# Reordering the hand-over from the first to the second graph-attention layer on all compute engines

A Trainium2 kernel in raw Bass, reviewed for correctness before it was run.

## The reference

~~~python
import numpy as np
import jax
import jax.numpy as jnp
def _softmax(x, axis=-1):
    return jax.nn.softmax(x, axis=axis)
def _gelu(x):
    return jax.nn.gelu(x, approximate=True)
def _silu(x):
    return jax.nn.silu(x)
def _sigmoid(x):
    return jax.nn.sigmoid(x)
def _layernorm(x, axis=-1, eps=1e-05):
    m = jnp.mean(x, axis=axis, keepdims=True)
    v = jnp.var(x, axis=axis, keepdims=True)
    return (x - m) / jnp.sqrt(v + eps)
def _scatter_add(tgt, idx, src, axis=0):
    return tgt.at[idx].add(src)
def _segment_sum(src, seg, n):
    return jax.ops.segment_sum(src, seg, n)
kernel_name = 'mk_adj_seq_d2_adj_r2_edc3fb'
def setup_inputs(seed: int=0):
    np.random.seed(seed)
    _w = jnp.asarray
    def _rec_inputs():
        import jax
        import jax.numpy as jnp
        _gk = jax.random.key(seed)
        x = -0.0002928 + 1 * jax.random.normal(jax.random.fold_in(_gk, 1), (64, 128, 256), jnp.float32)
        _a = jax.random.bernoulli(jax.random.fold_in(_gk, 2), 0.015625, (64, 128, 128))
        _a = jnp.logical_or(_a, jnp.swapaxes(_a, -1, -2))
        _a = jnp.logical_or(_a, jnp.eye(128, dtype=bool))
        _af = _a.astype(jnp.float32)
        adj = _af
        return (x, adj)
    x, adj = _rec_inputs()
    def _L0_gnn_setup():
        import jax, jax.numpy as jnp
        import numpy as np
        import math
        D_MODEL = 256
        NHEAD = 8
        HEAD_DIM = D_MODEL // NHEAD
        LN_EPS = 1e-05
        def _layernorm(x, g, b):
            mu = jnp.mean(x, axis=-1, keepdims=True)
            var = jnp.mean(jnp.square(x - mu), axis=-1, keepdims=True)
            return (x - mu) * jax.lax.rsqrt(var + LN_EPS) * g + b
        key = jax.random.key(seed)
        ks = jax.random.split(key, 12)
        B, N, D = (4, 1024, D_MODEL)
        s = 1.0 / math.sqrt(D)
        inp = {'hidden': jax.random.normal(ks[0], (B, N, D), jnp.float32), 'adjacency': (jax.random.uniform(ks[1], (B, N, N)) > 0.98).astype(jnp.float32), 'Wq': jax.random.normal(ks[2], (D, D), jnp.float32) * s, 'bq': jnp.zeros((D,), jnp.float32), 'Wk': jax.random.normal(ks[3], (D, D), jnp.float32) * s, 'bk': jnp.zeros((D,), jnp.float32), 'Wv': jax.random.normal(ks[4], (D, D), jnp.float32) * s, 'bv': jnp.zeros((D,), jnp.float32), 'Wo': jax.random.normal(ks[5], (D, D), jnp.float32) * s, 'bo': jnp.zeros((D,), jnp.float32), 'g1': jnp.ones((D,), jnp.float32), 'b1': jnp.zeros((D,), jnp.float32), 'g2': jnp.ones((D,), jnp.float32), 'b2': jnp.zeros((D,), jnp.float32), 'Wf1': jax.random.normal(ks[6], (D, 4 * D), jnp.float32) * s, 'bf1': jnp.zeros((4 * D,), jnp.float32), 'Wf2': jax.random.normal(ks[7], (4 * D, D), jnp.float32) * (1.0 / math.sqrt(4 * D)), 'bf2': jnp.zeros((D,), jnp.float32)}
        return inp
    _L0_gnn_all = _L0_gnn_setup()
    _L0_gnn_in = {k: v for k, v in _L0_gnn_all.items() if k in ('Wq', 'bq', 'Wk', 'bk', 'Wv', 'bv', 'Wo', 'bo', 'g1', 'b1', 'g2', 'b2', 'Wf1', 'bf1', 'Wf2', 'bf2')}
    del _L0_gnn_all
    def _L1_gnn_setup():
        import jax, jax.numpy as jnp
        import numpy as np
        EPS = 1e-06
        ALPHA = 0.2
        def layer_norm(x, g, b):
            mu = jnp.mean(x, axis=-1, keepdims=True)
            var = jnp.mean(jnp.square(x - mu), axis=-1, keepdims=True)
            return (x - mu) * jax.lax.rsqrt(var + EPS) * g + b
        def graph_attention(x, bias, W, a_src, a_dst):
            B, N, D = x.shape
            H, Dh = a_src.shape
            h = jnp.einsum('bnd,dhk->bhnk', x, W.reshape(D, H, Dh))
            s = jnp.einsum('bhnk,hk->bhn', h, a_src)
            t = jnp.einsum('bhnk,hk->bhn', h, a_dst)
            e = jax.nn.leaky_relu(s[:, :, :, None] + t[:, :, None, :], ALPHA)
            e = e + bias[:, None, :, :]
            attn = jax.nn.softmax(e, axis=-1)
            out = jnp.einsum('bhij,bhjk->bhik', attn, h)
            return out.transpose(0, 2, 1, 3).reshape(B, N, H * Dh)
        key = jax.random.key(seed)
        ks = jax.random.split(key, 8)
        B, N, D, H = (2, 1024, 256, 8)
        Dh = D // H
        sc = 1.0 / np.sqrt(D)
        return {'x': jax.random.normal(ks[0], (B, N, D), jnp.float32), 'bias': jax.random.normal(ks[1], (B, N, N), jnp.float32), 'W1': jax.random.normal(ks[2], (D, D), jnp.float32) * sc, 'a_src1': jax.random.normal(ks[3], (H, Dh), jnp.float32) * sc, 'a_dst1': jax.random.normal(ks[4], (H, Dh), jnp.float32) * sc, 'g1': jnp.ones((D,), jnp.float32), 'b1': jnp.zeros((D,), jnp.float32), 'W2': jax.random.normal(ks[5], (D, D), jnp.float32) * sc, 'a_src2': jax.random.normal(ks[6], (1, D), jnp.float32) * sc, 'a_dst2': jax.random.normal(ks[7], (1, D), jnp.float32) * sc, 'g2': jnp.ones((D,), jnp.float32), 'b2': jnp.zeros((D,), jnp.float32)}
    _L1_gnn_all = _L1_gnn_setup()
    _L1_gnn_in = {k: v for k, v in _L1_gnn_all.items() if k in ('W1', 'a_src1', 'a_dst1', 'g1', 'b1', 'W2', 'a_src2', 'a_dst2', 'g2', 'b2')}
    del _L1_gnn_all
    return {'x': x, 'adj': adj, 'L0_gnn_Wq': _L0_gnn_in['Wq'], 'L0_gnn_bq': _L0_gnn_in['bq'], 'L0_gnn_Wk': _L0_gnn_in['Wk'], 'L0_gnn_bk': _L0_gnn_in['bk'], 'L0_gnn_Wv': _L0_gnn_in['Wv'], 'L0_gnn_bv': _L0_gnn_in['bv'], 'L0_gnn_Wo': _L0_gnn_in['Wo'], 'L0_gnn_bo': _L0_gnn_in['bo'], 'L0_gnn_g1': _L0_gnn_in['g1'], 'L0_gnn_b1': _L0_gnn_in['b1'], 'L0_gnn_g2': _L0_gnn_in['g2'], 'L0_gnn_b2': _L0_gnn_in['b2'], 'L0_gnn_Wf1': _L0_gnn_in['Wf1'], 'L0_gnn_bf1': _L0_gnn_in['bf1'], 'L0_gnn_Wf2': _L0_gnn_in['Wf2'], 'L0_gnn_bf2': _L0_gnn_in['bf2'], 'L1_gnn_W1': _L1_gnn_in['W1'], 'L1_gnn_a_src1': _L1_gnn_in['a_src1'], 'L1_gnn_a_dst1': _L1_gnn_in['a_dst1'], 'L1_gnn_g1': _L1_gnn_in['g1'], 'L1_gnn_b1': _L1_gnn_in['b1'], 'L1_gnn_W2': _L1_gnn_in['W2'], 'L1_gnn_a_src2': _L1_gnn_in['a_src2'], 'L1_gnn_a_dst2': _L1_gnn_in['a_dst2'], 'L1_gnn_g2': _L1_gnn_in['g2'], 'L1_gnn_b2': _L1_gnn_in['b2']}
def reference(x, adj, L0_gnn_Wq, L0_gnn_bq, L0_gnn_Wk, L0_gnn_bk, L0_gnn_Wv, L0_gnn_bv, L0_gnn_Wo, L0_gnn_bo, L0_gnn_g1, L0_gnn_b1, L0_gnn_g2, L0_gnn_b2, L0_gnn_Wf1, L0_gnn_bf1, L0_gnn_Wf2, L0_gnn_bf2, L1_gnn_W1, L1_gnn_a_src1, L1_gnn_a_dst1, L1_gnn_g1, L1_gnn_b1, L1_gnn_W2, L1_gnn_a_src2, L1_gnn_a_dst2, L1_gnn_g2, L1_gnn_b2):
    import jax
    import jax.numpy as jnp
    def _L0_gnn_ref(hidden, adjacency, Wq, bq, Wk, bk, Wv, bv, Wo, bo, g1, b1, g2, b2, Wf1, bf1, Wf2, bf2):
        import jax, jax.numpy as jnp
        import numpy as np
        import math
        D_MODEL = 256
        NHEAD = 8
        HEAD_DIM = D_MODEL // NHEAD
        LN_EPS = 1e-05
        def _layernorm(x, g, b):
            mu = jnp.mean(x, axis=-1, keepdims=True)
            var = jnp.mean(jnp.square(x - mu), axis=-1, keepdims=True)
            return (x - mu) * jax.lax.rsqrt(var + LN_EPS) * g + b
        B, N, D = hidden.shape
        H, Hd = (NHEAD, HEAD_DIM)
        normed = _layernorm(hidden, g1, b1)
        q = (normed @ Wq + bq).reshape(B, N, H, Hd).transpose(0, 2, 1, 3)
        k = (normed @ Wk + bk).reshape(B, N, H, Hd).transpose(0, 2, 1, 3)
        v = (normed @ Wv + bv).reshape(B, N, H, Hd).transpose(0, 2, 1, 3)
        logits = jnp.einsum('bhnd,bhmd->bhnm', q, k) / math.sqrt(Hd)
        adj = adjacency[:, None, :, :]
        logits = logits + (2.0 * adj - 1.0)
        weights = jax.nn.softmax(logits, axis=-1)
        weights = weights * (0.25 + 0.75 * adj)
        weights = weights / jnp.maximum(weights.sum(axis=-1, keepdims=True), 1e-06)
        attended = jnp.einsum('bhnm,bhmd->bhnd', weights, v)
        attended = attended.transpose(0, 2, 1, 3).reshape(B, N, D)
        hidden = hidden + attended @ Wo + bo
        h2 = _layernorm(hidden, g2, b2)
        ff = jax.nn.gelu(h2 @ Wf1 + bf1, approximate=False) @ Wf2 + bf2
        return hidden + ff
    def _L1_gnn_ref(x, bias, W1, a_src1, a_dst1, g1, b1, W2, a_src2, a_dst2, g2, b2):
        import jax, jax.numpy as jnp
        import numpy as np
        EPS = 1e-06
        ALPHA = 0.2
        def layer_norm(x, g, b):
            mu = jnp.mean(x, axis=-1, keepdims=True)
            var = jnp.mean(jnp.square(x - mu), axis=-1, keepdims=True)
            return (x - mu) * jax.lax.rsqrt(var + EPS) * g + b
        def graph_attention(x, bias, W, a_src, a_dst):
            B, N, D = x.shape
            H, Dh = a_src.shape
            h = jnp.einsum('bnd,dhk->bhnk', x, W.reshape(D, H, Dh))
            s = jnp.einsum('bhnk,hk->bhn', h, a_src)
            t = jnp.einsum('bhnk,hk->bhn', h, a_dst)
            e = jax.nn.leaky_relu(s[:, :, :, None] + t[:, :, None, :], ALPHA)
            e = e + bias[:, None, :, :]
            attn = jax.nn.softmax(e, axis=-1)
            out = jnp.einsum('bhij,bhjk->bhik', attn, h)
            return out.transpose(0, 2, 1, 3).reshape(B, N, H * Dh)
        attn_in = layer_norm(x, g1, b1)
        attn = graph_attention(attn_in, bias, W1, a_src1, a_dst1) + x
        attn_in2 = layer_norm(attn, g2, b2)
        out = graph_attention(attn_in2, bias, W2, a_src2, a_dst2) + attn
        return out
    x = _L0_gnn_ref(x, adj, L0_gnn_Wq, L0_gnn_bq, L0_gnn_Wk, L0_gnn_bk, L0_gnn_Wv, L0_gnn_bv, L0_gnn_Wo, L0_gnn_bo, L0_gnn_g1, L0_gnn_b1, L0_gnn_g2, L0_gnn_b2, L0_gnn_Wf1, L0_gnn_bf1, L0_gnn_Wf2, L0_gnn_bf2)
    x = _L1_gnn_ref(x, adj, L1_gnn_W1, L1_gnn_a_src1, L1_gnn_a_dst1, L1_gnn_g1, L1_gnn_b1, L1_gnn_W2, L1_gnn_a_src2, L1_gnn_a_dst2, L1_gnn_g2, L1_gnn_b2)
    return x
_drawn_inputs = setup_inputs
def setup_inputs(seed=0):
    import zlib
    import numpy as np
    out = dict(_drawn_inputs(seed))
    spreads = {'L0_gnn_bq': (0.0, 0.304),
     'L0_gnn_bk': (0.0, 0.8),
     'L0_gnn_bv': (0.0, 0.1),
     'L0_gnn_bo': (0.0, 0.1),
     'L0_gnn_g1': (1.0, 0.2),
     'L0_gnn_b1': (0.0, 0.1),
     'L0_gnn_g2': (1.0, 0.2),
     'L0_gnn_b2': (0.0, 0.1),
     'L0_gnn_bf1': (0.0, 0.1),
     'L0_gnn_bf2': (0.0, 0.1),
     'L1_gnn_g1': (1.0, 0.2),
     'L1_gnn_b1': (0.0, 0.1),
     'L1_gnn_g2': (1.0, 0.2),
     'L1_gnn_b2': (0.0, 0.1)}
    factors = {'L1_gnn_a_src1': 5.222, 'L1_gnn_a_src2': 3.045}
    for name, (base, spread) in spreads.items():
        noise = np.random.default_rng([zlib.crc32(name.encode()), seed]).standard_normal(out[name].shape)
        drawn = base * np.exp(spread * noise) if base else spread * noise
        out[name] = jnp.asarray(drawn.astype(out[name].dtype))
    for name, factor in factors.items():
        out[name] = (out[name] * factor).astype(out[name].dtype)
    return out
~~~

## The kernel before

This version passed the check below.

Parts that the change does not touch are left out, as marked.

~~~python
from contextlib import ExitStack
import concourse.bass as bass
from concourse import mybir
F32 = mybir.dt.float32
F32R = mybir.dt.float32r
ALU = mybir.AluOpType
ACT = mybir.ActivationFunctionType
AX = mybir.AxisListType.X
P = 128
D = 256
KT = D // P
G = 4
W4 = G * P
H = 8
HD = D // H
HA = HD + 1
FF = 4 * D
FT = FF // P
LOGIT_SCALE = HD ** -0.5
LOG_3_4 = -0.2876820724517809
ROW_LIMIT = 4.6e28
HEAD_GROUPS = ((0, 3), (3, 3), (6, 2))
FACTOR_SHIFT = 40.0
RATIO_LIMIT = 5.5e34
FACTOR_LIMIT = 6.4e17
# ... lines 26 to 29 left out
def build(nc, x, adj, wq, bq, wk, bk, wv, bv, wo, bo, g1, b1, g2, b2, wf1, bf1, wf2, bf2,
          w1, as1, ad1, lg1, lb1, w2, as2, ad2, lg2, lb2, out):
    NG = x.shape[0]
    NC = NG // G
    assert x.shape[1:] == (P, D) and NC >= 4 and NC % 2 == 0
    adj_kept = nc.dram_tensor("adj_kept", [NC, P, G * P], F32, kind="Internal").ap()
    ctx = ExitStack()
    with ctx:
        def sb(name, shape, dt=F32):
            return ctx.enter_context(nc.sbuf_tensor(name, shape, dt))
        def sem(name):
            return ctx.enter_context(nc.semaphore(name))
# ... lines 42 to 78 left out
        REGION = 60 * 1024
# ... lines 80 to 156 left out
        CA, CB, CC, CD = 0, NC, 2 * NC, 3 * NC
        BK = ctx.enter_context(nc.psum_tensor("BK", [P, 8, 512], F32))
        F = [BK[:, 6, :], BK[:, 7, :]]
        LE = BK[:, 0:4, :].rearrange("p r (q n) -> p r q n", n=P)
        O_ps = BK[:, 4, 0:H * HA].rearrange("p (h c) -> p h c", c=HA)
        ROWS_PS = F[1]
# ... lines 163 to 206 left out
        C_START, Y_START = 1, 16
        EPS = {CA: eps_l0, CB: eps_l0, CC: eps_l1, CD: eps_l1}
        def nm_count(c, first):
            return c if first == CA else c - (CC - NC)
        def xs(i, g):
# ... lines 212 to 222 left out
        def by_graph(t):
            return t.rearrange("p (g a n) -> p g a n", g=G, a=4)
        def looped(eng, step, n=NC, tail=2):
            for i in range(2):
                step(i, 0, i)
# ... lines 228 to 239 left out
        def _(dve):
            def stats(c, i, g):
                dve.bn_stats(st[:, g, :], xs(i, g)).then_inc(ln_st, 1)
            def aggr(c):
                for g in range(G):
                    dve.bn_aggr(mv[:, g, :], st[:, g, :]).then_inc(ln_mv, 1)
            def normalise(c, i, graphs=range(G)):
                dve.wait_ge(ln_rs, c + 1)
                wait_for(dve, ln_t, c * KT)
                for g in graphs:
                    dve.tensor_scalar(xn[:, g, :], xs(i, g), mv[:, g, 0:1], rstd[:, g:g + 1],
                                      ALU.subtract, ALU.mult).then_inc(ln_xn, 1)
            def ln_lo(c):
                for kt in range(KT):
                    dve.wait_ge(ln_xh, c * KT + kt + 1)
                    dve.tensor_tensor(xl[:, kt, :], F[kt][:], xh[:, kt, :].bitcast(F32), ALU.subtract).then_inc(ln_xl, 1)
            def block_turn(c):
                dve.wait_ge(ln_xn, (c + 1) * G)
                wait_for(dve, ln_ld, (c - CB - 1) * 256)
                if c == CB + 1:
# ... lines 260 to 302 left out
            for g in range(G):
                if g == 2:
                    dve.wait_ge(x_in[0], 16)
                stats(0, 0, g)
            dve.wait_ge(ln_st, G)
            aggr(0)
            dve.wait_ge(rows_turned, 1)
# ... lines 310 to 332 left out
            def setup_biases():
                dve.wait_ge(w_late, 16 * (len(later_cols) + 2))
                dve.wait_ge(setup_pe, 3)
                done(dve.tensor_tensor(bo_bc[:], BK[:, 5, 0:D], bo_bc[:], ALU.add))
# ... lines 337 to 454 left out
            def a_step(i, half, par):
                first, tail = (isinstance(i, int) and i == n for n in (0, NC))
                for pp in range(2):
# ... lines 458 to 484 left out
                    if tail and pp == 0:
                        dve.wait_ge(ln_mv, (CB + 1) * G)
                        for g in (0, 1):
                            stats(CB + 1, 1, g)
# ... lines 489 to 493 left out
                    if pp == 0 and not tail:
                        a_stats(i, half, par, (2, 3))
                        dve.wait_ge(ln_st, (i + CA + 2) * G)
                    if back:
                        a_resid(*((i - 2, 2) if pp == 0 else (i - 1, 0)), s - 2)
                    if tail and pp == 0:
                        for g in (2, 3):
                            stats(CB + 1, 1, g)
                        dve.wait_ge(ln_st, (CB + 2) * G)
                        aggr(CB + 1)
                    if pp == 0 and not tail:
# ... lines 505 to 531 left out
            def b_step(i, half, par):
                final = isinstance(i, int) and i == NC - 1
                c = CC if final else i + CB + 2
                for f in range(5 if i == 0 else 0, FT):
                    if f == 1 and i != NC - 2:
                        dve.wait_ge(ln_st, (c + 1) * G)
                    if f == 6 and i == 0:
                        dve.wait_ge(ln_st, (CB + 3) * G)
                    gelu_lo(i, f)
                    if f == 0:
# ... lines 542 to 556 left out
                    if final and f == 5:
                        dve.wait_ge(b_x, 3 * G)
                        dve.wait_ge(ln_mv, (CC + 1) * G)
                        for g in range(G):
                            stats(CC + 1, 1, g)
                    if final and f == 6:
                        dve.wait_ge(ln_st, (CC + 2) * G)
                        dve.wait_ge(ln_xn, (CC + 1) * G)
                        aggr(CC + 1)
                    if final and f == 7:
                        dve.wait_ge(ln_mv, (CC + 2) * G)
                        for g in range(G):
                            stats(CC + 2, 2, g)
# ... lines 570 to 610 left out
            def far_stats(i):
                c = i + CC + 3
                wraps = isinstance(i, int) and i >= NC - 3
                nxt = i + 3 - NC if wraps else i + 3
                dve.wait_ge(ln_mv, c * G)
                if wraps:
                    dve.wait_ge(c_x, C_START + (nxt + 1) * G)
                for g in range(G):
                    stats(c, nxt, g)
# ... lines 620 to 623 left out
            def c_scale(i, h):
# ... lines 625 to 627 left out
                dve.scalar_tensor_tensor(out=pp[h][:].rearrange("p g n -> p (g n)"), in0=BK[:, h % 4, :], scalar=1.0,
                                         in1=gt_all[:, bass.ds(i * W4, W4)], op0=ALU.max, op1=ALU.mult).then_inc(c_pp, 1)
            def c_recip(i, par):
                dve.wait_ge(c_ev, i * len(HEAD_GROUPS) + len(HEAD_GROUPS))
                wait_for(dve, c_att, i * G + C_START)
                dve.reciprocal(crec[:], o_sb[par][:].rearrange("p g (h c) -> p g h c", c=HA)[:, :, :, HD]).then_inc(c_rec, 1)
            def d_bias(i, par):
# ... lines 635 to 642 left out
            def d_scale(i, par):
# ... lines 644 to 646 left out
                for g in range(G):
                    dve.scalar_tensor_tensor(out=pp[0][:, g, :], in0=BK[:, 4 * par + g, 0:P], scalar=f_col[:, g:g + 1], in1=gts(i, g),
                                             op0=ALU.max, op1=ALU.mult).then_inc(d_pp, 1)
            def d_norms(i, half, par, first, last):
                if first == 0:
                    dve.wait_ge(y_out[par], half * 16 + Y_START)
                dve.wait_ge(d_o, i * G + last + 1)
                dve.reciprocal(crec[:, first:last + 1, 0:1], BK[:, 4 * par + first:4 * par + last + 1, D:D + 1]).then_inc(d_rec, 1)
                dve.wait_ge(d_rec, i * 3 + min(first, 2) + 1)
                for g in range(first, last + 1):
                    dve.wait_ge(d_xb, i * G + g + 1)
                    dve.scalar_tensor_tensor(out=y_sb[par][:, g, :], in0=BK[:, 4 * par + g, 0:D], scalar=crec[:, g, 0:1],
                                             in1=xs(i, g), op0=ALU.mult, op1=ALU.add).then_inc(d_y, 1)
            def d_lo(i, par, kt):
                dve.wait_ge(ln_xh, (i + CD) * KT + kt + 1)
                dve.tensor_tensor(xld[par][:, kt, :], ln_bank(i, par, kt), xhd[par][:, kt, :].bitcast(F32), ALU.subtract).then_inc(ln_xl, 1)
            def c1_step(i, half, par):
                back = not (isinstance(i, int) and i == 0)
                if back:
# ... lines 666 to 671 left out
                if back:
                    c_scale(i - 1, 2)
                    c_scale(i - 1, 3)
                dve.wait_ge(ln_st, (i + CC + 3) * G)
                dve.wait_ge(ln_nm, nm_count(i + CC + 1, CC))
                if back:
                    row_shifts(i)
# ... lines 679 to 682 left out
                    c_scale(i - 1, 4)
                    c_scale(i - 1, 5)
                if back:
                    row_limits(i, par)
                if back:
                    c_scale(i - 1, 6)
                    c_scale(i - 1, 7)
                lo_part(i + 1, 1 - par)
                dve.wait_ge(c_bq, i + 1)
                hb_out(i, par, 0)
                far_stats(i)
            chunks(dve, b_step)
            dve.wait_ge(b_x, NG)
            looped(dve, c1_step, tail=4)
            last = (NC - 1) % 2
            hb_out(NC - 1, last, 1)
            for h in range(4):
                c_scale(NC - 1, h)
            c_recip(NC - 2, 1 - last)
            for h in range(4, H):
                c_scale(NC - 1, h)
            d_lo(1, 1, 0)
            d_lo(1, 1, 1)
            c_recip(NC - 1, last)
            def c2_step(i, half, par):
                at = i if isinstance(i, int) else 2
                back, old = at >= 1, at >= 2
                more, ahead, far = (not (isinstance(i, int) and i >= NC - n) for n in (1, 2, 3))
                older = (i - 2, half - 1, par)
                prev = (i - 1, half - (1 - par), 1 - par)
                if ahead:
                    dve.wait_ge(ln_nm, nm_count(i + CD + 1, CD))
                    dve.wait_ge(ln_st, (i + CD + 3) * G)
                if old:
                    d_norms(*older, 2, 3)
                if ahead:
                    aggr(i + CD + 2)
                if far:
                    dve.wait_ge(ln_mv, (i + CD + 3) * G)
                    stats(i + CD + 3, i + 3, 0)
                    stats(i + CD + 3, i + 3, 1)
                if back:
                    d_scale(i - 1, 1 - par)
                if far:
                    stats(i + CD + 3, i + 3, 2)
                    stats(i + CD + 3, i + 3, 3)
                d_bias(i, par)
                if back:
                    d_norms(*prev, 0, 0)
                if more and at >= 1:
                    d_lo(i + 1, 1 - par, 0)
                if i == 0:
                    d_cap(i)
                if back:
                    d_norms(*prev, 1, 1)
                if more and at >= 1:
                    d_lo(i + 1, 1 - par, 1)
            chunks(dve, c2_step)
            d_cap(NC - 1)
            d_norms(NC - 2, NC // 2 - 1, 0, 2, 3)
            d_scale(NC - 1, 1)
            d_norms(NC - 1, NC // 2 - 1, 1, 0, 0)
            d_norms(NC - 1, NC // 2 - 1, 1, 1, 1)
            d_norms(NC - 1, NC // 2 - 1, 1, 2, 3)
        @block.sync
        def _(sp):
            def gate(sem, value):
                if isinstance(value, int) and value <= 0:
                    return
                sp.wait_ge(sem, value)
                sp.sem_inc(sp_gates, 1)
            def kp(w):
                return w.rearrange("(k p) n -> p k n", p=P)
            def load_adj(i, par):
                blocks = adj[bass.ds(i * G, G)].rearrange("g (r p) (c n) -> c p g r n", p=32, n=32)
# ... lines 758 to 763 left out
            def load_a(i, half, par):
# ... lines 765 to 778 left out
                if isinstance(i, int) and i == 1:
                    sp.wait_ge(w_cols, 16 * len(first_cols))
                    for w, name in ((wf1, "wf1"), (wf2, "wf2")):
                        sp.dma_start(stage[name][:], kp(w)).then_inc(w_ff, 16)
# ... lines 783 to 785 left out
                    for vec, at in later_cols:
                        n = vec.shape[0] // P
                        sp.dma_start(col_rows[1][at:at + n, :], vec.rearrange("(k p) -> k p", p=P)).then_inc(w_late, 16)
            def a_step(i, half, par):
                if not (isinstance(i, int) and i == NC - 1):
# ... lines 791 to 802 left out
            def load_c(i, par, first):
                gate(c_gt, i - 1)
                sp.dma_start(adj_in[par][:].rearrange("p g n -> p (g n)"),
                             adj_kept[bass.ds(i, 1)].rearrange("o p n -> p (o n)")).then_inc(adj_ld[par], 16)
            def c1_step(i, half, par):
                if not (isinstance(i, int) and i == NC - 1):
                    load_c(i + 1, 1 - par, CC)
# ... lines 810 to 836 left out
            sp.wait_ge(y_out[0], Y_START + 16 * (NC // 2))
            sp.wait_ge(y_out[1], Y_START + 16 * (NC // 2))
        @block.gpsimd
        def _(pool):
            pool.sem_inc(c_att, C_START)
            pool.sem_inc(c_x, C_START)
            pool.memset(ident[:], 0.0).then_inc(s_ident, 1)
            pool.memset(neg_half[:], -0.5).then_inc(s_ident, 1)
            pool.memset(eps_l0[:], 1e-5).then_inc(s_ident, 1)
            pool.memset(eps_l1[:], 1e-6).then_inc(s_ident, 1)
            pool.memset(zero_g[:], 0.0).then_inc(s_ident, 1)
            pool.wait_ge(s_ident, 5)
            pool.affine_select(out=ident[:], in_=ident[:], compare_op=ALU.not_equal, fill=1.0, base=0,
                               pattern=[[-1, P]], channel_multiplier=1).then_inc(s_ident, 1)
            for r in range(2):
                pool.memset(v_sb[r][:], 1.0).then_inc(s_clear, 1)
            def add_bias(i, first, bias, signal):
                for g in range(G):
                    if first == CD and g == 2 and i > 1:
                        pool_cap(i - 1)
                    pool.wait_ge(ln_xn, (i + first) * G + G)
                    pool.tensor_tensor(xs(i, g), xs(i, g), bias[:], ALU.add).then_inc(signal, 1)
            def pool_cap(i):
                pool.wait_ge(d_ex, i * 3 + 1)
                pool.tensor_scalar(b_row[:], b_row[:], ROW_LIMIT, None, ALU.min).then_inc(d_cp, 1)
            def setup_gain(name, gain_at):
                w = stage[name]
                pool.wait_ge(setup_dve, setup_at["late"])
                pool.tensor_tensor(scaled[name][:], w[:],
                                   cols[:, gain_at:gain_at + KT].unsqueeze(2).to_broadcast([P, KT, w.shape[2]]),
                                   ALU.mult).then_inc(setup_pool, 1)
            def setup_lo(name, from_stage, hi_step):
                hi, lo = whl[name]
                n_out = stage[name].shape[2]
                pool.wait_ge(setup_act, hi_step)
                pool.tensor_tensor(lo[:, :, 0:n_out], (stage if from_stage else scaled)[name][:],
                                   hi[:, :, 0:n_out].bitcast(F32), ALU.subtract).then_inc(setup_pool, 1)
            def rstd_of(c, eps):
                pool.wait_ge(ln_mv, c * G + G)
                pool.tensor_tensor(ve[:], mv[:, :, 1], eps[:], ALU.add).then_inc(ln_ve, 1)
                pool.wait_ge(ln_ve, c + 1)
                pool.tensor_tensor(rstd[:], ve[:], neg_half[:], ALU.pow).then_inc(ln_rs, 1)
            def neg_mean_of(c, first):
                pool.wait_ge(ln_rs, c + 1)
                pool.tensor_tensor(ve[:], mv[:, :, 0], rstd[:], ALU.mult).then_inc(ln_mr, 1)
                pool.wait_ge(ln_mr, nm_count(c, first))
                pool.tensor_tensor(neg_mr[:], zero_g[:], ve[:], ALU.subtract).then_inc(ln_nm, 1)
                pool.wait_ge(ln_nm, nm_count(c, first))
            rstd_of(0, EPS[CA])
            for first, last in ((CA, NC - 1), (CB, NC - 1), (CC, NC - 1), (CD, NC - 1)):
                def norms(i, half, par, first=first):
                    final = isinstance(i, int) and i == NC - 1
                    if first == CC:
                        add_bias(i, CC, c1_bc, c_xb)
                        if not (isinstance(i, int) and i < 2):
                            residual_share(i - 2, par)
                    if first == CB:
                        add_bias(i, CB, bf2_bc, b_xb)
                    if first == CA and not (isinstance(i, int) and i == 0):
                        add_bias(i, CA, bo_bc, a_xb)
                    if first == CD:
                        add_bias(i, CD, c2_bc, d_xb)
                        if not (isinstance(i, int) and i >= NC - 2):
                            pool.wait_ge(ln_xn, (i + CD + 2) * G)
                            rstd_of(i + CD + 2, EPS[CD])
                            neg_mean_of(i + CD + 2, CD)
                    elif first == CC:
                        pool.wait_ge(ln_xn, (i + CC + 2) * G)
                        rstd_of(i + CC + 2, EPS[CC])
                        neg_mean_of(i + CC + 2, CC)
                    elif first == CB:
                        for c in (() if i == NC - 2 else (CC,) if i == NC - 1 else (i + CB + 2,)):
                            pool.wait_ge(ln_xn, c * G)
                            rstd_of(c, EPS[CC if c == CC else CB])
                    else:
                        pool.wait_ge(ln_xn, (i + first + 1) * G)
                        rstd_of(i + first + 1, EPS[first + NC] if final else EPS[first])
                        neg_mean_of(i + first + 1, first)
# ... lines 915 to 931 left out
                def residual_share(i, par):
                    for g in range(G):
                        pool.wait_ge(c_rec, i + 1)
                        wait_for(pool, c_x, i * G + C_START)
                        pool.tensor_tensor(atc[:, g, :].rearrange("p (h d) -> p h d", d=HD),
                                           o_sb[par][:, g, :].rearrange("p (h c) -> p h c", c=HA)[:, :, 0:HD],
                                           crec[:, g, :].unsqueeze(2).to_broadcast([P, H, HD]), ALU.mult).then_inc(c_att, 1)
                def residual_sum(i):
                    for g in range(G):
                        pool.wait_ge(c_xb, i * G + g + 1)
                        pool.wait_ge(c_att, i * G + g + 1 + C_START)
                        pool.tensor_tensor(xs(i, g), atc[:, g, :], xs(i, g), ALU.add).then_inc(c_x, 1)
                if first == CB:
                    pool.wait_ge(ln_xn, (CB + 1) * G)
                    rstd_of(CB + 1, EPS[CB])
                if first == CC:
                    pool.wait_ge(setup_dve, setup_at["all"])
                    pool.wait_ge(ln_xn, (CC + 1) * G)
                    rstd_of(CC + 1, EPS[CC])
                    neg_mean_of(CC + 1, CC)
                    pool.wait_ge(b_gl, NC * FT)
                    pool.wait_ge(ln_ld, (NC - 1) * 256)
                    pool.memset(sd[:], 0.0).then_inc(d_clear, 1)
                    for r in range(2):
                        pool.memset(hc[r][:, :, D:D + 1], 1.0).then_inc(d_clear, 1)
                (looped if first == CC else chunks)(pool, norms)
                if first == CC:
                    residual_share(NC - 2, NC % 2)
                    residual_sum(NC - 2)
                    residual_share(NC - 1, (NC - 1) % 2)
                    residual_sum(NC - 1)
        @block.scalar
        def _(act):
            act.wait_ge(rows_clear, 1)
            for vec, at in first_cols:
                n = vec.shape[0] // P
                act.dma_start(col_rows[0][at:at + n, :], vec.rearrange("(k p) -> k p", p=P)).then_inc(w_cols, 16)
            act.wait_ge(s_ident, 6)
            act.activation(warm[:], zero_g[:], ACT.Exp)
            def weight_hi(name, landed):
                act.wait_ge(setup_dve, setup_at["cols"])
                act.wait_ge(landed, 16)
                for kt in range(KT):
                    act.activation(whl[name][0][:, kt, :], stage[name][:, kt, :], ACT.Copy, scale=cols[:, 8 + kt:9 + kt]).then_inc(w_hi, 1)
            def setup_hi(name, from_stage, after_pool):
                act.wait_ge(setup_pool, after_pool)
                act.wait_ge(w_ff, 32)
                act.activation(whl[name][0][:, :, 0:stage[name].shape[2]], (stage if from_stage else scaled)[name][:],
# ... lines 980 to 1010 left out
            def a_att_copy(s):
                act.wait_ge(a_at, s + 1)
                wait_for(act, a_wo, s)
                act.activation(att_t[:], AT_ps, ACT.Copy).then_inc(a_ac, 1)
            def normalise(i, first, graphs):
                if isinstance(i, int) and i == NC - 1:
                    if first == CD:
# ... lines 1018 to 1021 left out
                c = i + first + 1
                act.wait_ge(ln_nm, nm_count(c, first))
                act.wait_ge(ln_t, c * KT)
                for g in graphs:
                    act.activation(xn[:, g, :], xs(nxt, g), ACT.Identity, scale=rstd[:, g:g + 1],
                                   bias=neg_mr[:, g:g + 1]).then_inc(ln_xn, 1)
            def a_step(i, half, par):
                first, tail = (isinstance(i, int) and i == n for n in (0, NC))
# ... lines 1030 to 1115 left out
            def gt_out(i, half, par):
                act.wait_ge(adj_ld[par], NC // 2 * 64 + (half + 1) * 16)
                act.activation(gt_all[:, bass.ds(i * W4, W4)], adj_in[par][:].rearrange("p g n -> p (g n)"), ACT.Exp).then_inc(c_gt, 1)
            def c1_step(i, half, par):
                back = not (isinstance(i, int) and i == 0)
                if back:
# ... lines 1122 to 1159 left out
            def d_hi(i, par, kt):
                act.wait_ge(ln_t, (i + CD) * KT + kt + 1)
                act.activation(xhd[par][:, kt, :], ln_bank(i, par, kt), ACT.Copy).then_inc(ln_xh, 1)
            def d_h_out(i, par, g):
# ... lines 1164 to 1169 left out
            def d_exps(i, par):
                for n, (dst, at, scale) in enumerate(((b_row, 0, 0.8), (e_row, P, 1.0), (f_row, P, 0.2))):
                    act.wait_ge(d_tb, i + 1)
                    wait_for(act, d_ft, i)
                    act.activation(dst[:], T_ps[par][:, at:at + P], ACT.Exp, bias=turn_bias[:, n:n + 1], scale=scale).then_inc(d_ex, 1)
            def d_f_out(i, par):
                act.wait_ge(d_ft, i + 1)
                wait_for(act, d_pp, i * G)
                act.activation(f_col[:], FC_ps[par], ACT.Copy).then_inc(d_fc, 1)
            def bq_out(i, par):
                act.wait_ge(r_t, i + 1)
                wait_for(act, c_o, (i - 1) * H)
                row = ROWS_PS[:].rearrange("p (g c) -> p g c", c=P)[:, :, 8:8 + H]
                act.activation(bq_sb[par][:], row, ACT.Copy).then_inc(c_bq, 1)
                act.activation(hb_view(par)[:, :, :, HD], row, ACT.Copy).then_inc(c_one, 1)
            def c_out_copy(i, par, k):
                first, heads = HEAD_GROUPS[k]
                if k == 0:
                    wait_for(act, c_att, (i - 1) * G + C_START)
                act.wait_ge(c_o, i * H + first + heads)
                act.activation(o_sb[par][:, :, first * HA:(first + heads) * HA],
                               BK[:, 4 + (par + k) % 2, 0:G * heads * HA].rearrange("p (g c) -> p g c", g=G), ACT.Copy).then_inc(c_ev, 1)
            chunks(act, b_step)
            looped(act, c1_step)
            last = (NC - 1) % 2
            c_out_copy(NC - 2, 1 - last, 1)
            c_out_copy(NC - 2, 1 - last, 2)
            normalise(0, CD, range(G))
            c_out_copy(NC - 1, last, 0)
            d_hi(1, 1, 0)
            d_hi(1, 1, 1)
            c_out_copy(NC - 1, last, 1)
            c_out_copy(NC - 1, last, 2)
            act.wait_ge(d_clear, 3)
            def c2_step(i, half, par):
                back = not (isinstance(i, int) and i == 0)
                more = back and not (isinstance(i, int) and i == NC - 1)
                if back:
                    normalise(i, CD, (0, 1))
                d_h_out(i, par, 0)
                if back:
                    normalise(i, CD, (2,))
                d_h_out(i, par, 1)
                d_columns(i, par, 0)
                if back:
                    d_f_out(i - 1, 1 - par)
                    normalise(i, CD, (3,))
                d_h_out(i, par, 2)
                d_columns(i, par, 1)
                d_h_out(i, par, 3)
# ... lines 1220 to 1226 left out
        def _(pe):
            def three(dst, w_hi, w_lo, m_hi, m_lo, start, stop):
                pe.matmul(dst, w_hi, m_hi, start=start, stop=False)
                pe.matmul(dst, w_hi, m_lo, start=False, stop=False)
                return pe.matmul(dst, w_lo, m_hi, start=False, stop=stop)
            def wide(dst, name, at):
                hi, lo = whl[name]
                for kt in range(KT):
# ... lines 1235 to 1244 left out
            def ln_turn(c, banks=F):
                pe.wait_ge(ln_xn, c * G + G)
                for kt in range(KT):
                    for g in range(G):
# ... lines 1249 to 1484 left out
            def c1_turn(i):
                wait_for(pe, c_pp, (i - 2) * H + 6)
                ln_turn(i + CC, [BK[:, kt, :] for kt in range(KT)])
            def d_ln_turn(i, par, kt):
                pe.wait_ge(ln_xn, (i + CD) * G + G)
                pe.wait_ge(ln_xl, (i + CD) * KT)
                for g in range(G):
                    r = pe.transpose(ln_bank(i, par, kt)[:, g * P:(g + 1) * P], xn[:, g, kt * P:(kt + 1) * P], ident[:])
# ... lines 1493 to 1499 left out
            def row_turn(i, par):
# ... lines 1501 to 1503 left out
                r.then_inc(r_t, 1)
            def ratios(i, par, t):
                pe.wait_ge(r_inv[t], i + 1)
                wait_for(pe, c_pp, i * H + 4 * t)
                for g in range(G):
                    n = slice(g * P, (g + 1) * P)
# ... lines 1510 to 1512 left out
                m.then_inc(r_q, 1)
            def c_av(i, par, h):
                k = h // 3
                first, heads = HEAD_GROUPS[k]
                pe.wait_ge(c_pp, i * H + h + 1)
                if h == 0:
                    pe.wait_ge(c_hb, i * 2 + 2)
                    pe.wait_ge(c_one, i + 1)
                if h == first:
                    wait_for(pe, c_ev, i * len(HEAD_GROUPS) + (k - 1))
                for g in range(G):
                    at = (g * heads + h - first) * HA
# ... lines 1525 to 1530 left out
            def c_h_out(g, par):
                r = tall(F[g // 2][:, (g % 2) * D:(g % 2 + 1) * D], "w1", g, g % 2 == 0, par)
                if g % 2 == 1:
                    r.then_inc(c_h, 1)
            def c1_step(i, half, par):
                back = not (isinstance(i, int) and i == 0)
                far = back and not (isinstance(i, int) and i == 1)
# ... lines 1538 to 1543 left out
                if far:
                    for h in range(4, H):
                        c_av(i - 2, par, h)
                if far:
                    ratios(i - 1, 1 - par, 1)
                c_h_out(0, par)
                c_h_out(1, par)
                if back and not far:
                    ratios(i - 1, 1 - par, 1)
                if back:
                    c1_turn(i + 1)
                else:
                    pe.wait_ge(b_x, NG)
                row_turn(i, par)
                if back:
                    for h in range(4):
                        c_av(i - 1, 1 - par, h)
                pe.wait_ge(c_one, i + 1)
                c_h_out(2, par)
                c_h_out(3, par)
            chunks(pe, b_step)
            pe.wait_ge(setup_act, 4)
            pe.wait_ge(setup_pool, 7)
            looped(pe, c1_step)
            last = (NC - 1) % 2
            pe.wait_ge(ln_xl, (CD + 1) * KT)
            ratios(NC - 1, last, 0)
            for h in range(4, H):
                c_av(NC - 2, 1 - last, h)
            ratios(NC - 1, last, 1)
            for h in range(4):
                c_av(NC - 1, last, h)
            pe.wait_ge(c_hb, NC * 2)
            d_ln_turn(1, 1, 0)
            d_ln_turn(1, 1, 1)
            for h in range(4, H):
                c_av(NC - 1, last, h)
            def d_h_hi(i, par, g):
                hi, lo = whl["w2"]
                dst, n = BK[:, 4 * par + g, 0:D + 2], slice(g * P, (g + 1) * P)
                pe.wait_ge(ln_xh, (i + CD) * KT + KT)
                wait_for(pe, d_y, (i - 2) * G + (g + 1))
                for kt in range(KT):
                    pe.matmul(dst, xhd[par][:, kt, n], hi[:, kt, :], start=(kt == 0), stop=False)
                    pe.matmul(dst, xhd[par][:, kt, n], lo[:, kt, :], start=False, stop=False)
            def d_h_lo(i, par, g):
                hi = whl["w2"][0]
                dst, n = BK[:, 4 * par + g, 0:D + 2], slice(g * P, (g + 1) * P)
                for kt in range(KT):
                    pe.wait_ge(ln_xl, (i + CD) * KT + kt + 1)
                    r = pe.matmul(dst, xld[par][:, kt, n], hi[:, kt, :], start=False, stop=(kt == KT - 1))
                r.then_inc(d_h, 1)
            def d_h_pair(i, par, g):
                d_h_hi(i, par, g)
                d_h_hi(i, par, g + 1)
                d_h_lo(i, par, g)
                d_h_lo(i, par, g + 1)
            def d_turn(i, par):
                pe.wait_ge(d_sd, i * 2 + 2)
                pe.wait_ge(d_hc, i * G + 3)
                for k in range(2):
                    r = pe.transpose(T_ps[par][:, k * P:(k + 1) * P], sd[:, k, :], ident[:])
                r.then_inc(d_t, 1)
            def d_outer(i, par):
                pe.wait_ge(d_cp, i + 1)
                pe.wait_ge(d_ex, i * 3 + 3)
                pe.wait_ge(d_hc, i * G + G)
                if not (isinstance(i, int) and i == NC - 1):
                    pe.wait_ge(ln_xl, (i + CD + 1) * KT + KT)
                for g in range(G):
                    row = slice(g * 32, g * 32 + 1)
                    r = pe.matmul(BK[:, 4 * par + g, 0:P], e_row[row, :], b_row[row, :], start=True, stop=True, tile_position=(g * 32, 0))
                r.then_inc(d_q, 1)
                pe.matmul(FC_ps[par], f_row[:], ident[:, 0:P:32], start=True, stop=True).then_inc(d_ft, 1)
            def d_av(i, par, g):
                pe.wait_ge(d_pp, i * G + g + 1)
                pe.matmul(BK[:, 4 * par + g, 0:D + 1], pp[0][:, g, :], hc[par][:, g, :], start=True, stop=True).then_inc(d_o, 1)
            def c2_step(i, half, par):
                back = not (isinstance(i, int) and i == 0)
                more = back and not (isinstance(i, int) and i == NC - 1)
                d_h_pair(i, par, 0)
                if back:
                    d_outer(i - 1, 1 - par)
                d_h_pair(i, par, 2)
                if back:
                    d_av(i - 1, 1 - par, 0)
                d_turn(i, par)
                if more:
                    d_ln_turn(i + 1, 1 - par, 0)
                    d_ln_turn(i + 1, 1 - par, 1)
                if back:
                    for g in range(1, G):
                        d_av(i - 1, 1 - par, g)
            pe.wait_ge(c_pp, NC * H)
            pe.wait_ge(c_ev, NC * len(HEAD_GROUPS))
            pe.wait_ge(d_clear, 3)
            chunks(pe, c2_step)
            d_outer(NC - 1, last)
            for g in range(G):
                d_av(NC - 1, last, g)
_INS = ['x', 'adj', 'L0_gnn_Wq', 'L0_gnn_bq', 'L0_gnn_Wk', 'L0_gnn_bk', 'L0_gnn_Wv', 'L0_gnn_bv', 'L0_gnn_Wo', 'L0_gnn_bo',
        'L0_gnn_g1', 'L0_gnn_b1', 'L0_gnn_g2', 'L0_gnn_b2', 'L0_gnn_Wf1', 'L0_gnn_bf1', 'L0_gnn_Wf2', 'L0_gnn_bf2',
        'L1_gnn_W1', 'L1_gnn_a_src1', 'L1_gnn_a_dst1', 'L1_gnn_g1', 'L1_gnn_b1',
        'L1_gnn_W2', 'L1_gnn_a_src2', 'L1_gnn_a_dst2', 'L1_gnn_g2', 'L1_gnn_b2']
def kernel(**inputs):
    import numpy as _np
    import concourse.bacc as _bacc
    from concourse import mybir as _mybir
    from concourse.bass_utils import run_bass_kernel_spmd as _run
    nc = _bacc.Bacc("TRN2", target_bir_lowering=False, num_devices=1)
    arrays, args = {}, []
    for name in _INS:
        a = _np.ascontiguousarray(inputs[name])
        arrays[f"in_{name}_dram"] = a
        args.append(nc.dram_tensor(f"in_{name}_dram", a.shape, _mybir.dt.from_np(a.dtype), kind="ExternalInput").ap())
    args.append(nc.dram_tensor("out_0_dram", inputs["x"].shape, _mybir.dt.float32, kind="ExternalOutput").ap())
# ... lines 1660 to 1663 left out
~~~

## The change

The change shortens the stretch between the last chunk of the first L1 attention and the first chunk of the second. LayerNorm statistics, bias addition and normalisation for the next layer's early chunks move up into the drain of the old layer. Chunk 0's first projection is interleaved on TensorE with the last attention products. The wide wait on `c_pp` is replaced by narrower ones per bank, the one on `c_ev` moves to chunk 1, and the second row cap moves from GpSimd to VectorE.

~~~diff
--- before.py
+++ after.py
@@ -697,42 +697,50 @@
             last = (NC - 1) % 2
             hb_out(NC - 1, last, 1)
             for h in range(4):
                 c_scale(NC - 1, h)
+            dve.wait_ge(ln_nm, nm_count(CD + 1, CD))
+            dve.wait_ge(ln_st, (CD + 3) * G)
+            aggr(CD + 2)
             c_recip(NC - 2, 1 - last)
             for h in range(4, H):
                 c_scale(NC - 1, h)
             d_lo(1, 1, 0)
             d_lo(1, 1, 1)
+            dve.wait_ge(ln_mv, (CD + 3) * G)
+            for g in range(G):
+                stats(CD + 3, 3, g)
             c_recip(NC - 1, last)
             def c2_step(i, half, par):
                 at = i if isinstance(i, int) else 2
                 back, old = at >= 1, at >= 2
                 more, ahead, far = (not (isinstance(i, int) and i >= NC - n) for n in (1, 2, 3))
                 older = (i - 2, half - 1, par)
                 prev = (i - 1, half - (1 - par), 1 - par)
-                if ahead:
+                if ahead and i > 0:
                     dve.wait_ge(ln_nm, nm_count(i + CD + 1, CD))
                     dve.wait_ge(ln_st, (i + CD + 3) * G)
                 if old:
                     d_norms(*older, 2, 3)
-                if ahead:
+                if ahead and i > 0:
                     aggr(i + CD + 2)
-                if far:
+                if far and i > 0:
                     dve.wait_ge(ln_mv, (i + CD + 3) * G)
                     stats(i + CD + 3, i + 3, 0)
                     stats(i + CD + 3, i + 3, 1)
                 if back:
                     d_scale(i - 1, 1 - par)
-                if far:
+                if far and i > 0:
                     stats(i + CD + 3, i + 3, 2)
                     stats(i + CD + 3, i + 3, 3)
                 d_bias(i, par)
+                if at == 1:
+                    dve.wait_ge(c_att, NC * G + C_START)
                 if back:
                     d_norms(*prev, 0, 0)
                 if more and at >= 1:
                     d_lo(i + 1, 1 - par, 0)
-                if i == 0:
+                if i < 2:
                     d_cap(i)
                 if back:
                     d_norms(*prev, 1, 1)
                 if more and at >= 1:
@@ -851,9 +859,9 @@
             for r in range(2):
                 pool.memset(v_sb[r][:], 1.0).then_inc(s_clear, 1)
             def add_bias(i, first, bias, signal):
                 for g in range(G):
-                    if first == CD and g == 2 and i > 1:
+                    if first == CD and g == 2 and i > 2:
                         pool_cap(i - 1)
                     pool.wait_ge(ln_xn, (i + first) * G + G)
                     pool.tensor_tensor(xs(i, g), xs(i, g), bias[:], ALU.add).then_inc(signal, 1)
             def pool_cap(i):
@@ -885,8 +893,10 @@
             rstd_of(0, EPS[CA])
             for first, last in ((CA, NC - 1), (CB, NC - 1), (CC, NC - 1), (CD, NC - 1)):
                 def norms(i, half, par, first=first):
                     final = isinstance(i, int) and i == NC - 1
+                    if first == CD and i == 0:
+                        return
                     if first == CC:
                         add_bias(i, CC, c1_bc, c_xb)
                         if not (isinstance(i, int) and i < 2):
                             residual_share(i - 2, par)
@@ -957,8 +967,12 @@
                 (looped if first == CC else chunks)(pool, norms)
                 if first == CC:
                     residual_share(NC - 2, NC % 2)
                     residual_sum(NC - 2)
+                    add_bias(0, CD, c2_bc, d_xb)
+                    pool.wait_ge(ln_xn, (CD + 2) * G)
+                    rstd_of(CD + 2, EPS[CD])
+                    neg_mean_of(CD + 2, CD)
                     residual_share(NC - 1, (NC - 1) % 2)
                     residual_sum(NC - 1)
         @block.scalar
         def _(act):
@@ -1191,14 +1205,14 @@
                                BK[:, 4 + (par + k) % 2, 0:G * heads * HA].rearrange("p (g c) -> p g c", g=G), ACT.Copy).then_inc(c_ev, 1)
             chunks(act, b_step)
             looped(act, c1_step)
             last = (NC - 1) % 2
+            normalise(0, CD, range(G))
             c_out_copy(NC - 2, 1 - last, 1)
             c_out_copy(NC - 2, 1 - last, 2)
-            normalise(0, CD, range(G))
-            c_out_copy(NC - 1, last, 0)
             d_hi(1, 1, 0)
             d_hi(1, 1, 1)
+            c_out_copy(NC - 1, last, 0)
             c_out_copy(NC - 1, last, 1)
             c_out_copy(NC - 1, last, 2)
             act.wait_ge(d_clear, 3)
             def c2_step(i, half, par):
@@ -1563,22 +1577,20 @@
                 c_h_out(3, par)
             chunks(pe, b_step)
             pe.wait_ge(setup_act, 4)
             pe.wait_ge(setup_pool, 7)
-            looped(pe, c1_step)
+            looped(pe, c1_step, tail=0)
             last = (NC - 1) % 2
+            c_av(NC - 2, 1 - last, 4)
+            c_av(NC - 2, 1 - last, 5)
             pe.wait_ge(ln_xl, (CD + 1) * KT)
             ratios(NC - 1, last, 0)
-            for h in range(4, H):
-                c_av(NC - 2, 1 - last, h)
-            ratios(NC - 1, last, 1)
-            for h in range(4):
-                c_av(NC - 1, last, h)
+            c_av(NC - 2, 1 - last, 6)
+            c_av(NC - 2, 1 - last, 7)
             pe.wait_ge(c_hb, NC * 2)
             d_ln_turn(1, 1, 0)
             d_ln_turn(1, 1, 1)
-            for h in range(4, H):
-                c_av(NC - 1, last, h)
+            ratios(NC - 1, last, 1)
             def d_h_hi(i, par, g):
                 hi, lo = whl["w2"]
                 dst, n = BK[:, 4 * par + g, 0:D + 2], slice(g * P, (g + 1) * P)
                 pe.wait_ge(ln_xh, (i + CD) * KT + KT)
@@ -1597,8 +1609,12 @@
                 d_h_hi(i, par, g)
                 d_h_hi(i, par, g + 1)
                 d_h_lo(i, par, g)
                 d_h_lo(i, par, g + 1)
+            def first_product(g):
+                pe.wait_ge(c_pp, (NC - 1) * H + g + 6)
+                d_h_hi(0, 0, g)
+                d_h_hi(0, 0, g + 1)
             def d_turn(i, par):
                 pe.wait_ge(d_sd, i * 2 + 2)
                 pe.wait_ge(d_hc, i * G + 3)
                 for k in range(2):
@@ -1620,12 +1636,14 @@
                 pe.matmul(BK[:, 4 * par + g, 0:D + 1], pp[0][:, g, :], hc[par][:, g, :], start=True, stop=True).then_inc(d_o, 1)
             def c2_step(i, half, par):
                 back = not (isinstance(i, int) and i == 0)
                 more = back and not (isinstance(i, int) and i == NC - 1)
-                d_h_pair(i, par, 0)
-                if back:
+                if i == 1:
+                    pe.wait_ge(c_ev, NC * len(HEAD_GROUPS))
+                if back:
+                    d_h_pair(i, par, 0)
                     d_outer(i - 1, 1 - par)
-                d_h_pair(i, par, 2)
+                    d_h_pair(i, par, 2)
                 if back:
                     d_av(i - 1, 1 - par, 0)
                 d_turn(i, par)
                 if more:
@@ -1633,10 +1651,20 @@
                     d_ln_turn(i + 1, 1 - par, 1)
                 if back:
                     for g in range(1, G):
                         d_av(i - 1, 1 - par, g)
-            pe.wait_ge(c_pp, NC * H)
-            pe.wait_ge(c_ev, NC * len(HEAD_GROUPS))
+            for h in range(4):
+                c_av(NC - 1, last, h)
+            first_product(0)
+            c_av(NC - 1, last, 4)
+            c_av(NC - 1, last, 5)
+            d_h_lo(0, 0, 0)
+            d_h_lo(0, 0, 1)
+            first_product(2)
+            c_av(NC - 1, last, 6)
+            c_av(NC - 1, last, 7)
+            d_h_lo(0, 0, 2)
+            d_h_lo(0, 0, 3)
             pe.wait_ge(d_clear, 3)
             chunks(pe, c2_step)
             d_outer(NC - 1, last)
             for g in range(G):
~~~

## The check

The check is the build for the chip, then a run in the instruction-level simulator with its race detector on. The run must end, and the outputs must be finite and agree with the reference within bounds. The ways it can end:

A. it passes
B. a data race: two accesses to the same memory (SBUF, PSUM or DRAM) that nothing orders, a PSUM bank conflict among them
C. a semaphore race: a wait that different increments can meet, or an increment or clear that is not ordered with a wait and can change what the wait sees
D. deadlock or hang: instructions wait on each other for ever, whether the build finds the cycle, the simulator stops, or the run times out
E. NaN or inf turns up in an output or on the way
F. wrong values: finite, but they differ from the reference by more than the check allows
G. a read of memory that was never written or still holds another tile's data, or an access out of bounds
H. the build refuses the kernel: no space, an operand or instruction that the hardware rules do not allow, or a check of the builder such as low-precision accumulation
I. the chip stops the program with an error

## The review, before the run

Values used: NC=16, G=4, H=8, KT=2, CD=48, C_START=1.

**PSUM banks 0–3 (highest traffic).**
- `ratios(15,1)` fills these banks and `c_scale(15,4..7)` reads bank `h % 4`.
- `first_product(0)` waits for `c_pp` ≥ 126, so heads 4 and 5 are read before banks 0 and 1 are overwritten. `first_product(2)` waits for 128, which covers banks 2 and 3.
- Between a pair's `d_h_hi` calls and its `d_h_lo` calls only `c_av` runs, in banks 4 and 5, and the pair's two groups have a bank each, so the open accumulation groups keep their bits. The Trainium skill's PSUM page says a `first_mm` clears bits only in its own bank and quadrants.
- `ratios(15,0)` still follows the wait for `ln_xl` ≥ 98, which frees the LN banks 0 and 1.

**Banks 4–7.**
- `c_av(15,0)`, `(15,3)` and `(15,6)` wait for `c_ev` ≥ 44, 45 and 46. Each matches the copy that last read that bank.
- Chunk 1's `d_h_pair` now carries the `c_ev` ≥ 48 wait itself (`if i == 1`).
- `d_ln_turn(1,1,*)` still follows `c_hb` ≥ 32. Its bank definition is not shown, but the old order only makes sense if it uses the F banks (6 and 7). Their next writer, `d_h_pair(1,1,2)`, comes after `ln_xl` ≥ 100.

**Deadlock walk.**
- ScalarE `normalise(0, CD)` needs `ln_nm` for chunk 49 and `ln_t` ≥ 98. Pool's `norms(15)` and PE's step 15 supply both without any help from the tail.
- That releases `d_ln_turn(1,1)`, then `ratios(15,1)`, which needs `c_pp` ≥ 124 and `r_inv[1]` ≥ 16, then `c_scale(15,4..7)`.
- DVE's `c_recip(14)` needs `c_ev` ≥ 45. That comes from `c_av(14,7)`, which PE issues before the LN turn.
- Pool's `rstd_of(50)` needs `ln_xn` ≥ 200 and `ln_mv` ≥ 204. Both precede anything that depends on Pool's `residual_share(15)`.
- `c_recip(15)` needs `c_att` ≥ 61 from `residual_share(14)`. No cycle found.

**LayerNorm state.**
- `aggr(50)` overwrites `mv` after `ln_nm` for 49, so Pool has read it.
- `stats(51)` overwrites `st` after `ln_mv` ≥ 204.
- `rstd` and `neg_mr` for 50 are written after `ln_xn` ≥ 200.
- `xs(3)` is complete: `c_recip(14)` waits for `c_att` ≥ 57, and Pool reached that well after `residual_sum(3)`.
- Every moved call is removed from step 0 by `i > 0` or by the early `return`, so `ln_mv`, `ln_st`, `ln_nm` and `d_xb` keep their totals.

**crec.** `ln_nm` for 50 used to imply that `residual_share(15)` was finished, and it no longer does. The new `dve.wait_ge(c_att, NC * G + C_START)` asks for 65 = 1 + 64 before `d_norms` writes `crec`. `d_scale(0)` and `d_bias(1)`, which run earlier, have no visible use of `crec`.

**Row cap.** DVE caps 0, 1 and 15, and Pool caps 2 to 14 (`i > 2`), which makes 16 `d_cp` increments. `pool_cap(2)` waits for `d_ex` ≥ 7. That lies behind `d_ft` ≥ 2 and therefore behind PE's `d_cp` ≥ 2, so the two incrementers cannot swap. `d_cap(1)` on DVE waits for `d_exps(1)`, which needs `d_bias(1)` (already issued) and `d_ft` ≥ 1.

**xs(0).** The early `add_bias(0, CD)` waits for `ln_xn` ≥ 196, so chunk 48 has been normalised. `d_norms` waits on `d_xb`.

**Loop forms.** `looped(pe, c1_step, tail=0)` runs trips 14 and 15 with a symbolic index. The visible PE step has no special case for the last trips. The comparisons `i < 2` and `i > 2` need plain integers from `chunks`. The old `i > 1` and `far` (which tests for 13) fit a full unroll.

**Operands and numerics.** Shapes, dtypes and arithmetic are unchanged.

**Least trusted place.** `residual_sum(15)` on Pool may now overlap DVE's chunk 0 `d_norms`, since `c_att` covers only the share. This is safe unless `y_sb` shares bytes with `atc` in the hidden region layout. The visible code gives no sign that it does: `hc` and `sd` are cleared at the start of the first layer, so the two layers' buffers appear to be laid out side by side.

Chances: A 0.83, B 0.06, C 0.02, D 0.05, E 0.01, F 0.02, G 0.005, H 0.005, I 0.
Forecast: A

## The result

The version passed the check. It also gave the right result on a Trainium2 chip.

## An earlier try

An earlier version of this change failed with a data race:

~~~text
PsumBankConflict: PSUM bank conflict (core 0): PE WRITE(BK) and the earlier DVE READ(BK) both use PSUM bank 0, partitions 0-31, and nothing orders them: the earlier instruction is DVE instruction #1554 and engine PE is only synchronized with DVE instructions through #1553. Two engines may not access one 2048-byte PSUM bank within the same 32-partition quadrant at the same time, reads included and whether or not their bytes overlap (here partitions 0-127 on DVE and 0-127 on PE): the bank is one single-ported RAM per partition and the hardware does not arbitrate. On trn2 the NEFF runs to completion and NRT reports TRAINIUM_NC_ERROR_TYPE_PSUM_COLLISION (NRT_EXEC_COMPLETED_WITH_ERR, code 1004), a colliding read can return corrupted data and a colliding Activation or DVE write is mostly dropped; measured for every pairing of a PE write, an Activation read or write and a DVE read or write in one block, clean across quadrants and across banks. Order the two with a semaphore wait, or put them on different banks. (neuron-cc's scheduler fences such pairs, in a pass concourse does not run; Tile serializes the accesses to each PSUM bank.)
[cut]
~~~

From that version to this one:

~~~diff
--- before.py
+++ after.py
@@ -1576,22 +1576,22 @@
                 c_h_out(2, par)
                 c_h_out(3, par)
             chunks(pe, b_step)
             pe.wait_ge(setup_act, 4)
             pe.wait_ge(setup_pool, 7)
             looped(pe, c1_step, tail=0)
             last = (NC - 1) % 2
             c_av(NC - 2, 1 - last, 4)
             c_av(NC - 2, 1 - last, 5)
+            pe.wait_ge(ln_xl, (CD + 1) * KT)
             ratios(NC - 1, last, 0)
             c_av(NC - 2, 1 - last, 6)
             c_av(NC - 2, 1 - last, 7)
-            pe.wait_ge(ln_xl, (CD + 1) * KT)
             pe.wait_ge(c_hb, NC * 2)
             d_ln_turn(1, 1, 0)
             d_ln_turn(1, 1, 1)
             ratios(NC - 1, last, 1)
             def d_h_hi(i, par, g):
                 hi, lo = whl["w2"]
                 dst, n = BK[:, 4 * par + g, 0:D + 2], slice(g * P, (g + 1) * P)
                 pe.wait_ge(ln_xh, (i + CD) * KT + KT)
                 wait_for(pe, d_y, (i - 2) * G + (g + 1))
~~~

## Which parts matter

Each of these was run through the same check:

- the change without its part at lines 701 to 706 (from `c_recip(NC - 2, 1 - last)`) of the kernel before: deadlocked ("DeadlockException: Deadlock detected! / simulate(): machine quiescent with 13 timeline(s) still parked — deadlock: /   core 0 I-17702: parked on DeviceAcquire { device: Engine { engine: PE, component: WAIT_STAGE }, role: OTHER, parts: DeviceParts { mask: 65535, mode: 0 } }")
- the change without its part at lines 730 to 855 (from `if back:`) of the kernel before: failed with a data race ("RaceCondition: Single-core race (core 0) / WRITE(crec_131) without proper synchronization with prior op READ(crec_131) which is Pool instruction #510, but this WRITE is only synchronized with Pool instructions through #509. / Prior Instruction I-5400 :  PL TensorTensor wait:S[c_x]>=61 out=[dt.float32@atc_120_set:[[1024, 128], [1, 256]]] in=[dt.float32@o_sb1_109_set:[[1056, 128], [33, 8], [1, 32]], dt.float32@crec_131_set:[[32, 128], [1, 8], [0, 32]]] op=AluOpType.mult  update:S[c_att]++1")
- the change without its part at lines 1601 to 1638 (from `def d_turn(i, par):`) of the kernel before: deadlocked ("DeadlockException: Deadlock detected! / simulate(): machine quiescent with 8 timeline(s) still parked — deadlock: /   core 0 I-17485: parked on SemWait { wait: SyncWait { sync_type: semaphore, id: 173, ant_name: Some("c_ev"), wait_mode: sem_ge_imm, wait_value: Some(48), wait_reg: None }, receive_overhead_ns: 12 }")

## Why

With 64 graphs and `G` = 4, `NC` = 16, so `CD` = 48. The change moves early work of the second attention into the drain of the first. A signal that used to order two engines in passing may no longer do so after such a move.

**Banks 0 and 1 before `ratios(NC - 1, last, 0)`.** This is decided by the earlier try. There `pe.wait_ge(ln_xl, (CD + 1) * KT)` stood after the `ratios` call. The only DVE count `ratios` itself takes on the chunk's attention products is `wait_for(pe, c_pp, i * H + 4 * t)`, which is 120 and ends at `c_scale(14, 7)`. In DVE's `c1_step` the next call is `lo_part(i + 1, 1 - par)`. For trip 15 that is LN chunk 48, which `c1_turn` turned into banks 0 and 1. The message (synchronised through #1553, conflict with #1554, bank 0) fits that read. `ln_xl` ≥ 98 counts both reads, and in this version it stands before `ratios`.

**`crec`.** Before the change, the `ln_nm` signal for LN chunk 50 came after `residual_share(15)` in Pool's order, so `d_norms` of chunk 0 was covered in passing. Now `neg_mean_of(CD + 2, CD)` precedes `residual_share(NC - 1, (NC - 1) % 2)`.

The run without that part raced exactly there. The Pool read has `wait:S[c_x]>=61`, and 61 = 15·4 + 1, and it reads `o_sb1`, so it is the share of chunk 15. `dve.wait_ge(c_att, NC * G + C_START)` asks for 65, the last of 64 share products. The same part also moved the row cap of chunk 1 to DVE. Whether that move is needed alone was not run.

**Moved calls and their counts.** Pool's tail runs `rstd_of(CD + 2, EPS[CD])`, which waits for `ln_mv` ≥ 204. Its supplier is `aggr(CD + 2)` in the DVE tail, because the guard `if ahead and i > 0` drops it from step 0. In the run without the DVE tail calls, `aggr(49)` leaves `ln_mv` at 200. Pool stops there, and DVE's step 1 later waits for the `ln_nm` that Pool would have sent. That run deadlocked. The printed line shows only a PE timeline, so the first engine to stop is read from the code.

**Last products of the first attention.** `c_av(15, ·)` now stands only in the interleaved block. Without that part, PE reaches the old `c_ev` ≥ 48 wait with no chunk 15 products issued. ScalarE's `c_out_copy(15, 0)` waits for `c_o` ≥ 123, `c_o` stops at 120 and `c_ev` at 45. The deadlock report names `c_ev` and 48, the value that both this PE wait and DVE's `c_recip(15)` ask for; the printed line does not name the engine. This shows that the parts depend on each other. It does not test the new bank waits.

**Banks 0–3 under `first_product`.** `pe.wait_ge(c_pp, (NC - 1) * H + g + 6)` gives 126 for banks 0 and 1, read by heads 4 and 5, and 128 for banks 2 and 3. One less would leave bank 1, or bank 3, unordered with DVE's read, which is the class of conflict the earlier try reported. A smaller value was not run.

The groups left open between `d_h_hi` and `d_h_lo` keep their sums because the matmuls in between write other banks: the pair's other group its own bank, and `c_av` banks 4 and 5. The Trainium skill, PSUM — Partial Sum Buffer, limits a group's opening clear to its own bank and quadrants.

**Banks 4 and 5.** `c_av(15, 0)`, `(15, 3)` and `(15, 6)` wait for `c_ev` ≥ 44, 45 and 46, the copies that last read those banks. The 48 wait before `d_h_pair` of chunk 1 covers the rest. Removing it alone was not run.

The evidence does not settle the layout in the lines left out, such as `ln_bank`, `T_ps` and `FC_ps`, beyond the fact that the race detector found no conflict. Nor does it say whether the new ScalarE order is needed or only faster.

## On a chip

This version also gave the right result on a Trainium2 chip, so nothing seen is open for that run. The Trainium skill, PSUM — Partial Sum Buffer, says the hardware does not arbitrate bank collisions and that near the edge of the overlap a colliding read can be wrong without an error. One good chip run alone would therefore not prove the ordering, and the race detector's pass carries that part.

## The review in hindsight

The forecast of A was right. Two steps decided it, and both match a failing run. One is "`ratios(15,0)` still follows the wait for `ln_xl` ≥ 98, which frees the LN banks 0 and 1", the exact order the earlier try got wrong. The other is the `crec` paragraph, which saw that the `ln_nm` signal for 50 no longer implies a finished `residual_share(15)` and checked the replacement at 65.

The count of moved calls ("Every moved call is removed from step 0") is the other side of the first deadlock run.

One step was weaker than its wording. The remark that the two layers' buffers "appear to be laid out side by side", drawn from where `hc` and `sd` are cleared, does not establish where `y_sb` and `atc` lie. That layout is not in the printed code. The review did mark this as its least trusted place, and no run failed there.

## What to carry to other kernels

When a producer's signal moves earlier in its engine's order, list every later instruction that the old position covered in passing, and give each reader or writer that still needs that order a wait that covers it; the `crec` race came from exactly such a lost order. When work on a PSUM bank is reordered, find the last reader or writer of that bank on every other engine and check that the wait counts past that very instruction, since the order in the earlier try ended one DVE instruction before the reported read of bank 0. When a call moves out of a loop trip, check that the removal and the new call come together, because with the call gone from both places the semaphore total falls short, and here the kernel deadlocked.
